# A change to a kernel

A Trainium2 kernel in raw Bass. Each change is traced through the code before it is run; then its result is given, and at the end why.

## The inputs

From the reference program:

~~~python
kernel_name = 'mk_xattn_ffn_d1_seqx_r8_8b2222'
~~~

The reference program's inputs, by name, type and shape:

~~~text
x: float32 [8, 128, 128]
ctx_1024: float32 [8, 120, 128]
L0_xattn_Wq: float32 [128, 128]
L0_xattn_bq: float32 [128]
L0_xattn_Wk: float32 [128, 128]
L0_xattn_bk: float32 [128]
L0_xattn_Wv: float32 [128, 128]
L0_xattn_bv: float32 [128]
L0_ffn_gate_w: float32 [8, 128]
L0_ffn_w1: float32 [8, 512, 128]
L0_ffn_w2: float32 [8, 128, 512]
L0_ffn_w3: float32 [8, 512, 128]
~~~

## The kernel

This version passes the check below.

~~~python
from contextlib import ExitStack
import concourse.bass as bass
from concourse import mybir
F32 = mybir.dt.float32
BF16 = mybir.dt.bfloat16
F16 = mybir.dt.float16
I32 = mybir.dt.int32
U32 = mybir.dt.uint32
ALU = mybir.AluOpType
ACT = mybir.ActivationFunctionType
AX = mybir.AxisListType
P = 128
def build(nc, x, ctxT, small, bv, w1T, w3T, w2T, out):
    B, S, D = x.shape
    C = ctxT.shape[1] // B
    E = small.shape[1] - 3 * D - 2
    H = w1T.shape[1] // E
    HC = H // P
    assert S == P and D == P and E == 8 and 4 * P <= 512 and H == 512
    G, TG = 2, B // 2
    TOK = B * S
    K2 = 2
    NPAIR = K2 * B
    NT = K2 * TOK // P + E + 2
    EPS = 1e-5
    SCALE = float(D) ** -0.5
    DR = D + K2
    tok_rows = nc.dram_tensor("tok_rows", [TOK, DR], F32, kind="Internal").ap()
    with ExitStack() as ctx:
        def sb(name, shape, dt=F32):
            return ctx.enter_context(nc.sbuf_tensor(name, shape, dt))
        def sem(name):
            return ctx.enter_context(nc.semaphore(name))
        bank = [ctx.enter_context(nc.psum_tensor(f"bank{i}", [P, 512], F32)) for i in range(8)]
        x_sb = sb("x_sb", [P, B, D])
        ctxT_sb = sb("ctxT_sb", [P, B, C])
        small_sb = sb("small_sb", [P, 3 * D + E + 2])
        wq_sb, wk_sb, wv_sb = (small_sb[:, c * D:(c + 1) * D] for c in range(3))
        gwT_sb = small_sb[:, 3 * D:3 * D + E]
        bq_sb = small_sb[:, 3 * D + E:3 * D + E + 1]
        bk_sb = small_sb[:, 3 * D + E + 1:3 * D + E + 2]
        bv_sb = sb("bv_sb", [P, D])
        w1_sb = sb("w1_sb", [P, E * H])
        w3_sb = sb("w3_sb", [P, E * H])
        w2_sb = sb("w2_sb", [P, E * H])
        ident = sb("ident", [P, P])
        before = sb("before", [P, P], BF16)
        ones = sb("ones", [P, P], BF16)
        iota_lane = sb("iota_lane", [P, P], BF16)
        iota_tile = sb("iota_tile", [P, NT], I32)
        iota_step = sb("iota_step", [P, E], I32)
        token_id = sb("token_id", [P, B])
        iota_raw = sb("iota_raw", [P, P + B + NT + 1], I32)
        iota_tilef = sb("iota_tilef", [P, NT])
        spare_row = sb("spare_row", [P, 1])
        minus_half = sb("minus_half", [P, B])
        zeros8 = sb("zeros8", [P, E])
        warm = sb("warm", [P, 1])
        stats = sb("stats", [P, 2, B, 6])
        meanvar = sb("meanvar", [P, 2, B, 2])
        vareps = sb("vareps", [P, 2, B])
        rstd = sb("rstd", [P, 2, B])
        xb = sb("xb", [P, B, D])
        xn = sb("xn", [P, B, D])
        xnT = sb("xnT", [P, B, P])
        qT = sb("qT", [P, B, P])
        kT = sb("kT", [P, B, C])
        v_sb = sb("v_sb", [C, B, D])
        smax = sb("smax", [P, B])
        nmax = sb("nmax", [P, B])
        probs = sb("probs", [P, B, C])
        psums = sb("psums", [P, B])
        rsum = sb("rsum", [P, B])
        pT = sb("pT", [C, B, P])
        x1 = sb("x1", [P, B, D])
        tok = sb("tok", [P, B, DR])
        x2n = tok[:, :, 0:D]
        x2nT = sb("x2nT", [P, B, P])
        gate = sb("gate", [P, B, E])
        top = sb("top", [P, B, 8])
        topi = sb("topi", [P, B, 8], U32)
        vdiff = sb("vdiff", [P, B])
        vexp = sb("vexp", [P, B])
        vden = sb("vden", [P, B])
        oh = sb("oh", [P, K2, B, E])
        member = sb("member", [P, B + 1, E], BF16)
        pick = sb("pick", [P, K2, B, E])
        rankf = sb("rankf", [P, K2, B])
        ranki = sb("ranki", [P, K2, B], I32)
        rtile = sb("rtile", [P, K2, B], I32)
        slane = sb("slane", [P, K2, B])
        lane_oh = sb("lane_oh", [P, K2, B, P], F16)
        over = sb("over", [P, E, E])
        ntile = sb("ntile", [P, E])
        tend = sb("tend", [P, E])
        tbase = sb("tbase", [P, E])
        pickt = sb("pickt", [P, K2, B, E])
        ptile = sb("ptile", [P, K2, B])
        stile = sb("stile", [P, K2, B])
        tile_oh = sb("tile_oh", [P, K2, B, 2, NT], F16)
        passed = sb("passed", [P, NT, E])
        expf = sb("expf", [P, NT])
        expc = sb("expc", [P, NT])
        pack2 = sb("pack2", [P, NT // 2])
        expert4 = sb("expert4", [P, NT // 2 - 1], I32)
        tcount = sb("tcount", [P, 1], I32)
        npairs_less3 = sb("npairs_less3", [P, 1], I32)
        slot_id = sb("slot_id", [P, NT])
        second_w = sb("second_w", [P, NT])
        first_w = sb("first_w", [P, NT])
        empty = sb("empty", [P, NT])
        spare = sb("spare", [P, NT])
        gather_id = sb("gather_id", [P, NT], U32)
        add_id = sb("add_id", [P, NT], U32)
        wpart = sb("wpart", [P, NT])
        slot_w = sb("slot_w", [P, NT])
        gid = [sb(f"gid{p}", [P, 1], U32) for p in range(2)]
        aid = [sb(f"aid{p}", [P, 1], U32) for p in range(2)]
        xg = [sb(f"xg{p}", [P, DR]) for p in range(2)]
        xgT = [sb(f"xgT{p}", [P, P]) for p in range(2)]
        sil = [sb(f"sil{p}", [P, H]) for p in range(2)]
        hid = [sb(f"hid{p}", [P, H]) for p in range(2)]
        hidT = [sb(f"hidT{p}", [P, H]) for p in range(2)]
        y_sb = [sb(f"y_sb{p}", [P, D]) for p in range(2)]
        ps_turn, ps_q, ps_k, ps_v, ps_s, ps_pT, ps_av, ps_rank = bank
        ps_gate = [ps_q, ps_k]
        ps_rank = [ps_pT, ps_rank]
        ps_fill = ps_v
        ps_xT, ps_y, ps_hT = bank[0], bank[3], bank[6]
        ps_a, ps_b = [bank[1], bank[2]], [bank[4], bank[5]]
        s_x = [sem(f"s_x_in{g}") for g in range(G)]
        s_small, s_bv = sem("s_small"), sem("s_bv")
        s_ctx = sem("s_ctx")
        s_w1, s_w3, s_w2 = sem("s_w1"), sem("s_w3"), sem("s_w2")
        s_raw = sem("s_raw")
        s_const = sem("s_const")
        s_ones, s_zero, s_warm = sem("s_ones"), sem("s_zero"), sem("s_warm")
        s_stat, s_mv, s_eps, s_rstd, s_xb = (sem(n) for n in ("s_stat", "s_mv", "s_eps", "s_rstd", "s_xb"))
        s_xn, s_x2n = sem("s_xn"), sem("s_x2n")
        s_turn, s_xnT = sem("s_turn"), sem("s_xnT")
        s_q, s_qT, s_k, s_kT, s_v, s_vsb = (sem(n) for n in ("s_q", "s_qT", "s_k", "s_kT", "s_v", "s_vsb"))
        s_score, s_smax, s_nmax, s_probs, s_rsum = (
            sem(n) for n in ("s_score", "s_smax", "s_nmax", "s_probs", "s_rsum"))
        s_pTp, s_pT, s_av, s_x1 = (sem(n) for n in ("s_pTp", "s_pT", "s_av", "s_x1"))
        s_turn2, s_x2nT, s_gate = sem("s_turn2"), sem("s_x2nT"), sem("s_gate")
        s_stored, s_rows = sem("s_stored"), sem("s_rows")
        s_vd, s_ve, s_pw = sem("s_vd"), sem("s_ve"), sem("s_pw")
        s_mem, s_rank, s_route = sem("s_mem"), sem("s_rank"), sem("s_route")
        s_slane, s_tile, s_fill, s_tab, s_ids, s_slot = (
            sem(n) for n in ("s_slane", "s_tile", "s_fill", "s_tab", "s_ids", "s_slot"))
        s_lane = [sem(f"s_lane{g}") for g in range(G)]
        s_ready = sem("s_ready")
        s_gid, s_aid, s_gat = sem("s_gid"), sem("s_aid"), [sem(f"s_gat{p}") for p in range(2)]
        s_xT, s_xgT, s_a, s_b, s_sil, s_hid, s_hT, s_hidT, s_y, s_ysb, s_add = (
            sem(n) for n in ("s_xT", "s_xgT", "s_a", "s_b", "s_sil", "s_hid", "s_hT", "s_hidT",
                             "s_y", "s_ysb", "s_add"))
        s_wpart, s_wsel = sem("s_wpart"), sem("s_wsel")
        def grp(t, g):
            return t[:, g * TG:(g + 1) * TG]
        def pairs_of(eng):
            eng.wait_ge(s_tab, 1)
            return eng.value_load(npairs_less3[0:1, 0:1], min_val=TOK * K2 // P // 2 - 3,
                                  max_val=(NT - 2) // 2 - 3) + 3
        CHOICES = (1, 0)
        def lanes_of(eng, g):
            for c in CHOICES:
                for t in range(g * TG, (g + 1) * TG):
                    eng.tensor_scalar(lane_oh[:, c, t, :], iota_lane[:, :], slane[:, c, t:t + 1], None,
                                      ALU.is_equal).then_inc(s_lane[g], 1)
        block = ctx.enter_context(nc.Block())
        @block.sync
        def _(sp):
            xv = x.rearrange("b s d -> s b d")
            cv = ctxT.rearrange("d (b c) -> d b c", b=B)
            sp.dma_start(grp(x_sb, 0), grp(xv, 0)).then_inc(s_x[0], 16)
            sp.dma_start(small_sb[:, :], small).then_inc(s_small, 16)
            sp.dma_start(ctxT_sb[:, :, :], cv).then_inc(s_ctx, 16)
            sp.dma_start(grp(x_sb, 1), grp(xv, 1)).then_inc(s_x[1], 16)
            sp.dma_start(bv_sb[:, :], bv.rearrange("(o d) -> o d", o=1).broadcast_to([P, D])).then_inc(s_bv, 16)
            half = E * H // 2
            for w_sb, w, s_w in ((w1_sb, w1T, s_w1), (w3_sb, w3T, s_w3), (w2_sb, w2T, s_w2)):
                for c in range(2):
                    sp.dma_start(w_sb[:, c * half:(c + 1) * half], w[:, c * half:(c + 1) * half]).then_inc(s_w, 16)
            rows = tok_rows.rearrange("(b s) d -> s b d", s=S)
            base_rows = out[0:TOK, :].rearrange("(b s) d -> s b d", s=S)
            for g in range(G):
                sp.wait_ge(s_x1, (g + 1) * TG)
                sp.dma_start(grp(base_rows, g), grp(x1, g)).then_inc(s_stored, 16)
            sp.dma_start(out[TOK:TOK + P, :], x1[:, 0, :]).then_inc(s_stored, 16)
            sp.wait_ge(s_x2n, B)
            sp.wait_ge(s_pw, 3)
            sp.dma_start(rows, tok[:, :, :]).then_inc(s_rows, 16)
            sp.wait_ge(s_stored, 48)
            sp.wait_ge(s_rows, 16)
        @block.gpsimd
        def _(pool):
            nc.gpsimd.memset(ident[:, :], 0.0).then_inc(s_raw, 1)
            nc.gpsimd.memset(before[:, :], 1.0).then_inc(s_raw, 1)
            nc.gpsimd.memset(minus_half[:, :], -0.5).then_inc(s_const, 1)
            pool.wait_ge(s_raw, 2)
            nc.gpsimd.affine_select(out=ident[:, :], in_=ident[:, :], compare_op=ALU.not_equal, fill=1.0,
                                    base=0, pattern=[[-1, P]], channel_multiplier=1).then_inc(s_const, 1)
            nc.gpsimd.affine_select(out=before[:, :], in_=before[:, :], compare_op=ALU.is_gt, fill=0.0,
                                    base=0, pattern=[[1, P]], channel_multiplier=-1).then_inc(s_const, 1)
            def rsqrt(n, g):
                k = n * G + g
                pool.wait_ge(s_const, 1)
                pool.wait_ge(s_eps, k + 1)
                nc.gpsimd.tensor_tensor(grp(rstd[:, n], g), grp(vareps[:, n], g), minus_half[:, 0:TG],
                                        ALU.pow).then_inc(s_rstd, 1)
            rsqrt(0, 0)
            for at, n, pattern, b, m in ((0, P, [[1, P]], 0, 0), (P, B, [[P, B]], P, 1),
                                         (P + B, NT, [[1, NT]], 0, 0), (P + B + NT, 1, [[0, 1]], TOK + P, 1)):
                nc.gpsimd.iota(iota_raw[:, at:at + n], pattern=pattern, base=b,
                               channel_multiplier=m).then_inc(s_raw, 1)
            for t, pattern, b, m in ((iota_tile, [[1, NT]], 0, 0), (iota_step, [[P, E]], 0, 0)):
                nc.gpsimd.iota(t[:, :], pattern=pattern, base=b, channel_multiplier=m).then_inc(s_const, 1)
            rsqrt(0, 1)
            pool.wait_ge(s_raw, 6)
            for t, at in ((iota_lane, 0), (token_id, P), (iota_tilef, P + B), (spare_row, P + B + NT)):
                nc.gpsimd.tensor_copy(t[:, :], iota_raw[:, at:at + t.shape[1]]).then_inc(s_const, 1)
            pool.wait_ge(s_bv, 16)
            for g in range(G):
                pool.wait_ge(s_x[g], 16)
                nc.gpsimd.tensor_tensor(grp(xb, g), grp(x_sb, g), bv_sb[:, :].unsqueeze(1).broadcast_to([P, TG, D]),
                                        ALU.add).then_inc(s_xb, 1)
            rsqrt(1, 0)
            rsqrt(1, 1)
            pool.wait_ge(s_slane, 1)
            lanes_of(nc.gpsimd, 0)
            def gather(p, ids):
                pool.wait_ge(s_rows, 16)
                nc.gpsimd.indirect_dma_start(
                    xg[p][:, :], None, tok_rows[:, :],
                    bass.IndirectOffsetOnAxis(ap=ids, axis=0)).then_inc(s_gat[p], 16)
            pool.wait_ge(s_ids, 1)
            for p in range(2):
                gather(p, gather_id[:, p:p + 1])
            def add_tile(i, p, free=True):
                pool.wait_ge(s_ids, 2)
                if free:
                    pool.wait_ge(s_add, 16 * i)
                nc.gpsimd.tensor_copy(aid[p][:, :], add_id[:, bass.ds(i, 1)]).then_inc(s_aid, 1)
                pool.wait_ge(s_ysb, i + 1)
                pool.wait_ge(s_aid, i + 1)
                pool.sem_inc(s_ready, 1)
                nc.gpsimd.indirect_dma_start(
                    out[:, :], bass.IndirectOffsetOnAxis(ap=aid[p][:, 0:1], axis=0), y_sb[p][:, :], None,
                    compute_op=ALU.add).then_inc(s_add, 16)
            def gather_next(i, p, gathers):
                pool.wait_ge(s_gat[p], gathers)
                nc.gpsimd.tensor_copy(gid[p][:, :], gather_id[:, bass.ds(i, 1)]).then_inc(s_gid, 1)
                pool.wait_ge(s_xT, i - 1)
                pool.wait_ge(s_wsel, i - 1)
                pool.wait_ge(s_gid, i - 1)
                pool.sem_inc(s_ready, 1)
                gather(p, gid[p][:, :])
            n = pairs_of(pool)
            gather_next(2, 0, 16)
            gather_next(3, 1, 16)
            pool.wait_ge(s_stored, 48)
            gather_next(4, 0, 32)
            add_tile(0, 0, False)
            with pool.Fori(1, n - 2) as j:
                gather_next(2 * j + 3, 1, 16 * j + 16)
                add_tile(2 * j - 1, 1)
                gather_next(2 * j + 4, 0, 16 * j + 32)
                add_tile(2 * j, 0)
            gather_next(2 * n - 1, 1, 16 * n - 16)
            add_tile(2 * n - 5, 1)
            add_tile(2 * n - 4, 0)
            add_tile(2 * n - 3, 1)
            add_tile(2 * n - 2, 0)
            add_tile(2 * n - 1, 1)
            pool.wait_ge(s_add, 32 * n)
        @block.scalar
        def _(act):
            def copy_kT(g):
                act.wait_ge(s_k, g + 1)
                nc.scalar.activation(grp(kT, g), ps_k[:, 0:TG * C], ACT.Identity,
                                     bias=bk_sb[:, 0:1]).then_inc(s_kT, 1)
            def copy_v(g):
                act.wait_ge(s_v, g + 1)
                nc.scalar.activation(grp(v_sb, g), ps_v[0:C, :], ACT.Copy).then_inc(s_vsb, 1)
            def copy_xnT(g):
                act.wait_ge(s_turn, g + 1)
                nc.scalar.activation(grp(xnT, g), ps_turn[:, :], ACT.Copy).then_inc(s_xnT, 1)
            def copy_qT(g):
                act.wait_ge(s_q, g + 1)
                nc.scalar.activation(grp(qT, g), ps_q[:, :], ACT.Identity,
                                     bias=bq_sb[:, 0:1]).then_inc(s_qT, 1)
            def softmax(g):
                act.wait_ge(s_nmax, g + 1)
                for t in range(g * TG, (g + 1) * TG):
                    k = t % TG
                    ins = nc.scalar.activation(probs[:, t, :], ps_s[:, k * C:(k + 1) * C], ACT.Exp,
                                               bias=nmax[:, t:t + 1], scale=SCALE,
                                               accum_out=psums[:, t:t + 1])
                    ins.then_inc(s_probs, 1)
            def copy_pT(g):
                act.wait_ge(s_pTp, g + 1)
                nc.scalar.activation(grp(pT, g), ps_pT[0:C, :], ACT.Copy).then_inc(s_pT, 1)
            def copy_x2nT(g):
                act.wait_ge(s_turn2, g + 1)
                nc.scalar.activation(grp(x2nT, g), ps_turn[:, :], ACT.Copy).then_inc(s_x2nT, 1)
            act.wait_ge(s_zero, 2)
            nc.scalar.activation(warm[:, :], zeros8[:, 0:1], ACT.Exp).then_inc(s_warm, 1)
            act.wait_ge(s_small, 16)
            copy_kT(0)
            copy_xnT(0)
            copy_kT(1)
            copy_qT(0)
            copy_v(0)
            copy_xnT(1)
            softmax(0)
            copy_pT(0)
            softmax(1)
            copy_pT(1)
            copy_x2nT(0)
            copy_x2nT(1)
            act.wait_ge(s_vd, 1)
            nc.scalar.activation(vexp[:, :], vdiff[:, :], ACT.Exp).then_inc(s_ve, 1)
            act.wait_ge(s_warm, 1)
            nc.scalar.activation(warm[:, :], zeros8[:, 0:1], ACT.Silu).then_inc(s_warm, 1)
            def silu(i, q, free):
                act.wait_ge(s_a, i + 1)
                if free:
                    act.wait_ge(s_hid, i - 1)
                nc.scalar.activation(sil[q][:, :], ps_a[q][:, :], ACT.Silu).then_inc(s_sil, 1)
            def copy_hidT(i, p, free):
                act.wait_ge(s_hT, i + 1)
                if free:
                    act.wait_ge(s_y, i - 1)
                nc.scalar.activation(hidT[p][:, :], ps_hT[:, :], ACT.Copy).then_inc(s_hidT, 1)
            n = pairs_of(act)
            silu(0, 0, False)
            copy_hidT(0, 0, False)
            silu(1, 1, False)
            copy_hidT(1, 1, False)
            silu(2, 0, True)
            with act.Fori(1, n - 1) as j:
                for p in range(2):
                    copy_hidT(2 * j + p, p, True)
                    silu(2 * j + p + 1, 1 - p, True)
            copy_hidT(2 * n - 2, 0, True)
            silu(2 * n - 1, 1, True)
            copy_hidT(2 * n - 1, 1, True)
        @block.vector
        def _(dve):
            dve_ = nc.vector
            dve_.memset(ones[:, :], 1.0).then_inc(s_ones, 1)
            dve_.memset(member[:, B, :], 0.0).then_inc(s_zero, 1)
            dve_.memset(zeros8[:, :], 0.0).then_inc(s_zero, 1)
            def norm_stats(n, g, src):
                k = n * G + g
                for t in range(g * TG, (g + 1) * TG):
                    if n:
                        dve.wait_ge(s_x1, t + 1)
                    ins = dve_.bn_stats(stats[:, n, t, :], src[:, t, :])
                ins.then_inc(s_stat, 1)
                dve.wait_ge(s_stat, k + 1)
                for t in range(g * TG, (g + 1) * TG):
                    ins = dve_.bn_aggr(meanvar[:, n, t, :], stats[:, n, t, :])
                ins.then_inc(s_mv, 1)
                dve.wait_ge(s_mv, k + 1)
                dve_.tensor_scalar(grp(vareps[:, n], g), grp(meanvar[:, n], g)[:, :, 1], EPS, None,
                                   ALU.add).then_inc(s_eps, 1)
            def normalise(n, g, src, dst, s_done):
                dve.wait_ge(s_rstd, n * G + g + 1)
                for t in range(g * TG, (g + 1) * TG):
                    dve_.tensor_scalar(dst[:, t, :], src[:, t, :], meanvar[:, n, t, 0:1],
                                       rstd[:, n, t:t + 1], ALU.subtract, ALU.mult).then_inc(s_done, 1)
            def row_max(g):
                dve.wait_ge(s_score, g + 1)
                dve_.tensor_reduce(grp(smax, g), ps_s[:, 0:TG * C].rearrange("p (t c) -> p t c", t=TG),
                                   AX.X, ALU.max).then_inc(s_smax, 1)
                dve.wait_ge(s_smax, g + 1)
                dve_.tensor_scalar(grp(nmax, g), grp(smax, g), -SCALE, None, ALU.mult).then_inc(s_nmax, 1)
            def row_sum(g):
                dve.wait_ge(s_probs, (g + 1) * TG)
                dve_.reciprocal(grp(rsum, g), grp(psums, g)).then_inc(s_rsum, 1)
            def residual(g):
                dve.wait_ge(s_rsum, g + 1)
                dve.wait_ge(s_av, g + 1)
                dve.wait_ge(s_xb, g + 1)
                for t in range(g * TG, (g + 1) * TG):
                    k = t % TG
                    ins = dve_.scalar_tensor_tensor(out=x1[:, t, :], in0=ps_av[:, k * D:(k + 1) * D],
                                                    scalar=rsum[:, t:t + 1], in1=xb[:, t, :],
                                                    op0=ALU.mult, op1=ALU.add)
                    ins.then_inc(s_x1, 1)
            route = [0]
            def link(ins):
                route[0] += 1
                ins.then_inc(s_route, 1)
                dve.wait_ge(s_route, route[0])
            def of(t, g):
                return t[:, :, g * TG:(g + 1) * TG]
            def top_two(g):
                dve.wait_ge(s_gate, g + 1)
                link(dve_.tensor_copy(grp(gate, g), ps_gate[g][:, 0:TG * E].rearrange("p (t e) -> p t e", t=TG)))
                for t in range(g * TG, (g + 1) * TG):
                    ins = dve_.max(top[:, t, :], gate[:, t, :])
                link(ins)
                for t in range(g * TG, (g + 1) * TG):
                    ins = dve_.max_index(topi[:, t, :], top[:, t, :], gate[:, t, :])
                link(ins)
                link(dve_.tensor_tensor(
                    of(oh, g), iota_tile[:, 0:E].unsqueeze(1).unsqueeze(1).broadcast_to([P, K2, TG, E]),
                    grp(topi, g)[:, :, 0:K2].rearrange("p t c -> p c t").unsqueeze(3).broadcast_to([P, K2, TG, E]),
                    ALU.is_equal))
                dve_.tensor_tensor(grp(member, g), grp(oh[:, 0], g), grp(oh[:, 1], g), ALU.add).then_inc(s_mem, 1)
            def ranks_of(g):
                dve.wait_ge(s_rank, g + 1)
                r = ps_rank[g][:, 0:TG * E].rearrange("p (t e) -> p t e", t=TG)
                for c in range(K2):
                    ins = dve_.tensor_tensor(grp(pick[:, c], g), r, grp(oh[:, c], g), ALU.mult)
                link(ins)
                link(dve_.tensor_reduce(of(rankf, g), of(pick, g), AX.X, ALU.add))
                link(dve_.tensor_copy(of(ranki, g), of(rankf, g)))
                link(dve_.tensor_scalar(of(rtile, g), of(ranki, g), 7, None, ALU.arith_shift_right))
                dve_.scalar_tensor_tensor(out=of(slane, g), in0=of(rtile, g), scalar=float(-P),
                                               in1=of(rankf, g), op0=ALU.mult, op1=ALU.add).then_inc(s_slane, 1)
            dve.wait_ge(s_x[0], 16)
            norm_stats(0, 0, x_sb)
            dve.wait_ge(s_x[1], 16)
            normalise(0, 0, x_sb, xn, s_xn)
            norm_stats(0, 1, x_sb)
            normalise(0, 1, x_sb, xn, s_xn)
            row_max(0)
            dve.wait_ge(s_q, 2)
            dve_.tensor_scalar(grp(qT, 1), ps_q[:, :].rearrange("p (t s) -> p t s", t=TG), bq_sb[:, 0:1], None,
                               ALU.add).then_inc(s_qT, 1)
            dve.wait_ge(s_v, 2)
            dve_.tensor_copy(grp(v_sb, 1), ps_v[0:C, :].rearrange("p (t d) -> p t d", t=TG)).then_inc(s_vsb, 1)
            row_max(1)
            row_sum(0)
            residual(0)
            norm_stats(1, 0, x1)
            row_sum(1)
            residual(1)
            normalise(1, 0, x1, x2n, s_x2n)
            norm_stats(1, 1, x1)
            dve.wait_ge(s_const, 9)
            top_two(0)
            normalise(1, 1, x1, x2n, s_x2n)
            ranks_of(0)
            top_two(1)
            dve_.tensor_tensor(vdiff[:, :], top[:, :, 1], top[:, :, 0], ALU.subtract).then_inc(s_vd, 1)
            dve.wait_ge(s_ve, 1)
            dve_.tensor_scalar(vden[:, :], vexp[:, :], 1.0, None, ALU.add).then_inc(s_pw, 1)
            dve.wait_ge(s_pw, 1)
            dve_.reciprocal(tok[:, :, D], vden[:, :]).then_inc(s_pw, 1)
            dve.wait_ge(s_pw, 2)
            dve_.tensor_tensor(tok[:, :, D + 1], vexp[:, :], tok[:, :, D], ALU.mult).then_inc(s_pw, 1)
            ranks_of(1)
            dve.wait_ge(s_slane, 2)
            count = ps_rank[1][:, TG * E:(TG + 1) * E]
            link(dve_.tensor_tensor(over[:, :, :], count.unsqueeze(2).broadcast_to([P, E, E]),
                                    iota_step[:, :].unsqueeze(1).broadcast_to([P, E, E]), ALU.is_gt))
            link(dve_.tensor_reduce(ntile[:, :], over[:, :, :], AX.X, ALU.add))
            link(dve_.tensor_tensor_scan(tend[:, :], ntile[:, :], zeros8[:, :], 0.0, ALU.add, ALU.add))
            link(dve_.tensor_tensor(tbase[:, :], tend[:, :], ntile[:, :], ALU.subtract))
            link(dve_.tensor_tensor(pickt[:, :, :, :].rearrange("p c t e -> p (c t) e"),
                                    oh[:, :, :, :].rearrange("p c t e -> p (c t) e"),
                                    tbase[:, :].unsqueeze(1).broadcast_to([P, NPAIR, E]), ALU.mult))
            link(dve_.tensor_reduce(ptile[:, :, :], pickt[:, :, :, :], AX.X, ALU.add))
            link(dve_.tensor_tensor(stile[:, :, :], ptile[:, :, :], rtile[:, :, :], ALU.add))
            for c in CHOICES:
                link(dve_.tensor_tensor(tile_oh[:, c, :, 1, :], iota_tilef[:, :].unsqueeze(1).broadcast_to([P, B, NT]),
                                        stile[:, c].unsqueeze(2).broadcast_to([P, B, NT]), ALU.is_equal))
                dve_.tensor_tensor(tile_oh[:, c, :, 0, :], tile_oh[:, c, :, 1, :],
                                   token_id[:, :].unsqueeze(2).broadcast_to([P, B, NT]),
                                   ALU.mult).then_inc(s_tile, 1)
            lanes_of(dve_, 1)
            dve.wait_ge(s_fill, 1)
            dve_.tensor_scalar(gather_id[:, :], ps_fill[:, 0:NT], float(-P), 0.0, ALU.add, ALU.max).then_inc(s_ids, 1)
            link(dve_.tensor_scalar(tcount[:, :], tend[:, E - 1:E], -5.0, None, ALU.add))
            dve_.tensor_scalar(npairs_less3[:, :], tcount[:, :], 1, None, ALU.arith_shift_right).then_inc(s_tab, 1)
            link(dve_.tensor_tensor(passed[:, :, :], tend[:, :].unsqueeze(1).broadcast_to([P, NT, E]),
                                    iota_tile[:, :].unsqueeze(2).broadcast_to([P, NT, E]), ALU.is_le))
            link(dve_.tensor_reduce(expf[:, :], passed[:, :, :], AX.X, ALU.add))
            link(dve_.tensor_scalar(expc[:, :], expf[:, :], float(E - 1), None, ALU.min))
            link(dve_.scalar_tensor_tensor(out=pack2[:, :], in0=expc[:, 1:NT:2], scalar=float(E),
                                           in1=expc[:, 0:NT:2], op0=ALU.mult, op1=ALU.add))
            dve_.scalar_tensor_tensor(out=expert4[:, :], in0=pack2[:, 1:NT // 2], scalar=float(E * E),
                                      in1=pack2[:, 0:NT // 2 - 1], op0=ALU.mult, op1=ALU.add).then_inc(s_tab, 1)
            dve_.tensor_copy(second_w[:, :], ps_fill[:, NT:2 * NT]).then_inc(s_slot, 1)
            link(dve_.tensor_scalar(empty[:, :], ps_fill[:, 0:NT], 0.0, None, ALU.is_equal))
            dve.wait_ge(s_slot, 1)
            dve_.tensor_scalar(first_w[:, :], second_w[:, :], -1.0, 1.0, ALU.mult, ALU.add).then_inc(s_slot, 1)
            link(dve_.tensor_scalar(spare[:, :], empty[:, :], spare_row[:, 0:1], None, ALU.mult))
            link(dve_.scalar_tensor_tensor(out=slot_id[:, :], in0=ps_fill[:, 0:NT], scalar=float(-P),
                                           in1=spare[:, :], op0=ALU.add, op1=ALU.add))
            dve_.tensor_copy(add_id[:, :], slot_id[:, :]).then_inc(s_ids, 1)
            dve.wait_ge(s_slot, 2)
            def copy_xT(i, p, free):
                dve.wait_ge(s_xT, i + 1)
                if free:
                    dve.wait_ge(s_b, i - 1)
                dve_.tensor_copy(xgT[p][:, :], ps_xT[:, 0:P]).then_inc(s_xgT, 1)
            def pick_weight(i, p):
                dve.wait_ge(s_xT, i + 1)
                dve_.tensor_scalar(wpart[:, bass.ds(i, 1)], second_w[:, bass.ds(i, 1)], xg[p][:, D + 1:D + 2], None,
                                   ALU.mult).then_inc(s_wpart, 1)
                dve.wait_ge(s_wpart, i + 1)
                dve_.scalar_tensor_tensor(out=slot_w[:, bass.ds(i, 1)], in0=first_w[:, bass.ds(i, 1)],
                                          scalar=xg[p][:, D:D + 1], in1=wpart[:, bass.ds(i, 1)],
                                          op0=ALU.mult, op1=ALU.add).then_inc(s_wsel, 1)
            def gate_mul(i, p, free):
                dve.wait_ge(s_sil, i + 1)
                dve.wait_ge(s_b, i + 1)
                if free:
                    dve.wait_ge(s_hT, i - 1)
                dve_.tensor_tensor(hid[p][:, :], ps_b[p][:, :], sil[p][:, :], ALU.mult).then_inc(s_hid, 1)
            def weigh(i, p, free):
                dve.wait_ge(s_y, i + 1)
                if free:
                    dve.wait_ge(s_add, 16 * i - 16)
                dve.wait_ge(s_wsel, i + 1)
                dve_.tensor_scalar(y_sb[p][:, :], ps_y[:, 0:D], slot_w[:, bass.ds(i, 1)], None,
                                   ALU.mult).then_inc(s_ysb, 1)
            n = pairs_of(dve)
            copy_xT(0, 0, False)
            pick_weight(0, 0)
            copy_xT(1, 1, False)
            pick_weight(1, 1)
            gate_mul(0, 0, False)
            copy_xT(2, 0, True)
            pick_weight(2, 0)
            gate_mul(1, 1, False)
            weigh(0, 0, False)
            copy_xT(3, 1, True)
            pick_weight(3, 1)
            gate_mul(2, 0, True)
            weigh(1, 1, False)
            with dve.Fori(1, n - 1) as j:
                for p in range(2):
                    i = 2 * j + p
                    copy_xT(i + 2, p, True)
                    pick_weight(i + 2, p)
                    gate_mul(i + 1, 1 - p, True)
                    weigh(i, p, True)
            gate_mul(2 * n - 1, 1, True)
            weigh(2 * n - 2, 0, True)
            weigh(2 * n - 1, 1, True)
        @block.tensor
        def _(pe):
            mm = nc.tensor.matmul
            def keys(g):
                if g:
                    pe.wait_ge(s_kT, g)
                mm(ps_k[:, 0:TG * C], wk_sb, grp(ctxT_sb, g), start=True, stop=True).then_inc(s_k, 1)
            def values(g):
                if g:
                    pe.wait_ge(s_vsb, g)
                for t in range(g * TG, (g + 1) * TG):
                    k = t % TG
                    last = mm(ps_v[0:C, k * D:(k + 1) * D], ctxT_sb[:, t, :], wv_sb, start=True, stop=True)
                last.then_inc(s_v, 1)
            def turn(g, src, s_src, s_free, s_done):
                if s_free is not None:
                    pe.wait_ge(*s_free)
                for t in range(g * TG, (g + 1) * TG):
                    k = t % TG
                    pe.wait_ge(s_src, t + 1)
                    last = nc.tensor.transpose(ps_turn[:, k * P:(k + 1) * P], src[:, t, :], ident[:, :])
                last.then_inc(s_done, 1)
            def queries(g):
                pe.wait_ge(s_xnT, g + 1)
                if g:
                    pe.wait_ge(s_qT, g)
                mm(ps_q[:, :], wq_sb, grp(xnT, g), start=True, stop=True).then_inc(s_q, 1)
            def scores(g):
                pe.wait_ge(s_qT, g + 1)
                pe.wait_ge(s_kT, g + 1)
                if g:
                    pe.wait_ge(s_probs, g * TG)
                for t in range(g * TG, (g + 1) * TG):
                    k = t % TG
                    last = mm(ps_s[:, k * C:(k + 1) * C], qT[:, t, :], kT[:, t, :], start=True, stop=True)
                last.then_inc(s_score, 1)
            def turn_probs(g):
                if g:
                    pe.wait_ge(s_pT, g)
                for t in range(g * TG, (g + 1) * TG):
                    k = t % TG
                    pe.wait_ge(s_probs, t + 1)
                    last = nc.tensor.transpose(ps_pT[0:C, k * P:(k + 1) * P], probs[:, t, :], ident[:, :])
                last.then_inc(s_pTp, 1)
            def attend(g):
                pe.wait_ge(s_pT, g + 1)
                pe.wait_ge(s_vsb, g + 1)
                if g:
                    pe.wait_ge(s_x1, g * TG)
                for t in range(g * TG, (g + 1) * TG):
                    k = t % TG
                    last = mm(ps_av[:, k * D:(k + 1) * D], pT[:, t, :], v_sb[:, t, :], start=True, stop=True)
                last.then_inc(s_av, 1)
            def gates(g):
                pe.wait_ge(s_x2nT, g + 1)
                for t in range(g * TG, (g + 1) * TG):
                    k = t % TG
                    last = mm(ps_gate[g][:, k * E:(k + 1) * E], x2nT[:, t, :], gwT_sb, start=True, stop=True)
                last.then_inc(s_gate, 1)
            def count_before(g):
                pe.wait_ge(s_mem, g + 1)
                nb, lo = TG + g, g * TG
                tiles = TG * G if g else TG - 1
                r = ps_rank[g][:, 0:nb * E].rearrange("p (b e) -> p b e", b=nb)
                mm(r, before[:, :], member[:, lo:lo + nb, :], start=True, stop=False)
                for t in range(tiles):
                    later = max(t + 1 - lo, 0)
                    last = mm(r[:, later:, :], ones[:, :],
                              member[:, t, :].unsqueeze(1).broadcast_to([P, nb - later, E]),
                              start=False, stop=(t == tiles - 1))
                last.then_inc(s_rank, 1)
            def keep_busy(bank, n):
                for _ in range(n):
                    mm(bank[:, :], ones[:, :], ones[:, :].unsqueeze(1).broadcast_to([P, 4, P]),
                       start=True, stop=True)
            pe.wait_ge(s_ones, 1)
            keep_busy(ps_rank[1], 10)
            pe.wait_ge(s_const, 3)
            pe.wait_ge(s_small, 16)
            pe.wait_ge(s_ctx, 16)
            keys(0)
            turn(0, xn, s_xn, None, s_turn)
            keys(1)
            queries(0)
            values(0)
            turn(1, xn, s_xn, (s_xnT, 1), s_turn)
            scores(0)
            queries(1)
            values(1)
            turn_probs(0)
            scores(1)
            attend(0)
            keep_busy(ps_rank[1], 2)
            turn_probs(1)
            attend(1)
            keep_busy(ps_rank[1], 6)
            turn(0, x2n, s_x2n, (s_xnT, 2), s_turn2)
            gates(0)
            keep_busy(ps_rank[1], 8)
            turn(1, x2n, s_x2n, (s_x2nT, 1), s_turn2)
            pe.wait_ge(s_zero, 1)
            pe.wait_ge(s_pT, 2)
            count_before(0)
            gates(1)
            keep_busy(ps_rank[1], 4)
            count_before(1)
            keep_busy(ps_av, 10)
            pe.wait_ge(s_vsb, 2)
            order = [(c, g * TG + k) for g in range(G) for c in CHOICES for k in range(TG)]
            for k, (c, t) in enumerate(order):
                pe.wait_ge(s_tile, CHOICES.index(c) + 1)
                pe.wait_ge(s_lane[k // TG // K2], k % (TG * K2) + 1)
                mine = (1 + c) * NT
                last = mm(ps_fill[:, 0:mine], lane_oh[:, c, t, :],
                          tile_oh[:, c, t, 0:1 + c].rearrange("p a t -> p (a t)"),
                          start=(k == 0), stop=(k == NPAIR - 1))
            last.then_inc(s_fill, 1)
            keep_busy(ps_av, 6)
            def turn_tokens(i, gathers, p, free=True):
                pe.wait_ge(s_gat[p], gathers)
                if free:
                    pe.wait_ge(s_xgT, i)
                nc.tensor.transpose(ps_xT[:, 0:P], xg[p][:, 0:D], ident[:, :]).then_inc(s_xT, 1)
            def first(i, e, p, free):
                pe.wait_ge(s_xgT, i + 1)
                if free:
                    pe.wait_ge(s_sil, i - 1)
                mm(ps_a[p][:, :], xgT[p][:, :], w1_sb[:, bass.ds(e * H, H)], start=True, stop=True)\
                    .then_inc(s_a, 1)
            def second(i, e, p, free):
                if free:
                    pe.wait_ge(s_hid, i - 1)
                mm(ps_b[p][:, :], xgT[p][:, :], w3_sb[:, bass.ds(e * H, H)], start=True, stop=True)\
                    .then_inc(s_b, 1)
            def turn_hidden(i, p, free=True):
                pe.wait_ge(s_hid, i + 1)
                if free:
                    pe.wait_ge(s_hidT, i)
                for c in range(HC):
                    last = nc.tensor.transpose(ps_hT[:, c * P:(c + 1) * P], hid[p][:, c * P:(c + 1) * P], ident[:, :])
                last.then_inc(s_hT, 1)
            def third(i, e, p, free=True):
                pe.wait_ge(s_hidT, i + 1)
                if free:
                    pe.wait_ge(s_ysb, i)
                for c in range(HC):
                    last = mm(ps_y[:, 0:D], hidT[p][:, c * P:(c + 1) * P], w2_sb[:, bass.ds(e * H + c * D, D)],
                              start=(c == 0), stop=(c == HC - 1))
                last.then_inc(s_y, 1)
            def experts_of(j):
                w = pe.value_load(expert4[0:1, bass.ds(j, 1)], min_val=0, max_val=E ** 4 - 1)
                return [w % E, (w // E) % E, (w // E ** 2) % E, w // E ** 3]
            def pair(j, e, free=True, gathered=True):
                for p in range(2):
                    i = 2 * j + p
                    third(i, e[p], p, free or p)
                    first(i + 2, e[p + 2], p, True)
                    turn_hidden(i + 1, 1 - p)
                    if gathered or p == 0:
                        turn_tokens(i + 3, 16 * (j + 2 + p), 1 - p)
                    second(i + 2, e[p + 2], p, True)
            n = pairs_of(pe)
            pe.wait_ge(s_w1, 32)
            pe.wait_ge(s_w3, 32)
            pe.wait_ge(s_w2, 32)
            pe.wait_ge(s_tab, 2)
            e = experts_of(0)
            turn_tokens(0, 16, 0, False)
            first(0, e[0], 0, False)
            turn_tokens(1, 16, 1)
            second(0, e[0], 0, False)
            first(1, e[1], 1, False)
            turn_hidden(0, 0, False)
            turn_tokens(2, 32, 0)
            second(1, e[1], 1, False)
            pair(0, e, free=False)
            with pe.Fori(1, n - 2) as j:
                pair(j, experts_of(j))
            e = experts_of(n - 2)
            pair(n - 2, e, gathered=False)
            third(2 * n - 2, e[2], 0)
            turn_hidden(2 * n - 1, 1)
            third(2 * n - 1, e[3], 1)
def kernel(**inputs):
    import numpy as np
    import concourse.bacc as bacc
    from concourse.bass_utils import run_bass_kernel_spmd
    E, H, D = inputs["L0_ffn_w1"].shape
    P = 128
    arrays = {
        "x": inputs["x"],
        "ctxT": np.transpose(inputs["ctx_1024"], (2, 0, 1)).reshape(D, -1),
        "small": np.concatenate([inputs["L0_xattn_Wq"], inputs["L0_xattn_Wk"], inputs["L0_xattn_Wv"],
                                 np.transpose(inputs["L0_ffn_gate_w"]),
                                 inputs["L0_xattn_bq"][:, None], inputs["L0_xattn_bk"][:, None]], axis=1),
        "bv": inputs["L0_xattn_bv"],
        "w1T": np.transpose(inputs["L0_ffn_w1"], (2, 0, 1)).reshape(D, E * H),
        "w3T": np.transpose(inputs["L0_ffn_w3"], (2, 0, 1)).reshape(D, E * H),
        "w2T": np.transpose(np.reshape(inputs["L0_ffn_w2"], (E, D, H // P, P)), (3, 0, 2, 1)).reshape(P, E * H),
    }
    nc = bacc.Bacc("TRN2", target_bir_lowering=False, num_devices=1)
    feeds, args = {}, []
    for name, a in arrays.items():
        a = np.ascontiguousarray(a)
        feeds[f"in_{name}"] = a
        args.append(nc.dram_tensor(f"in_{name}", a.shape, mybir.dt.from_np(a.dtype), kind="ExternalInput").ap())
    tokens = inputs["x"].shape[0] * inputs["x"].shape[1]
    res = nc.dram_tensor("out_rows", (tokens + P, D), F32, kind="ExternalOutput").ap()
    build(nc, *args, res)
    r = run_bass_kernel_spmd(nc, [feeds], core_ids=[0])
    return r.results[0]["out_rows"][:tokens].reshape(inputs["x"].shape)
~~~

## The check

Each version is built for the chip and then run in the instruction-level simulator with its race detector on. The run must end, and the outputs must be finite and agree with the reference within bounds. A version can fail by a data race, a semaphore race, a deadlock, NaN or inf, wrong values, a read of memory that it has not written, or a refusal by the build. The simulator fills memory that was never written with NaN and refuses most reads of bytes that still belong to an earlier tile.

## Change 1, to the kernel above

~~~diff
--- before.py
+++ after.py
@@ -76,7 +76,6 @@
         tok = sb("tok", [P, B, DR])
         x2n = tok[:, :, 0:D]
         x2nT = sb("x2nT", [P, B, P])
-        gate = sb("gate", [P, B, E])
         top = sb("top", [P, B, 8])
         topi = sb("topi", [P, B, 8], U32)
         vdiff = sb("vdiff", [P, B])
@@ -85,8 +84,7 @@
         oh = sb("oh", [P, K2, B, E])
         member = sb("member", [P, B + 1, E], BF16)
         pick = sb("pick", [P, K2, B, E])
-        rankf = sb("rankf", [P, K2, B])
-        ranki = sb("ranki", [P, K2, B], I32)
+        rank = sb("rank", [P, K2, B], I32)
         rtile = sb("rtile", [P, K2, B], I32)
         slane = sb("slane", [P, K2, B])
         lane_oh = sb("lane_oh", [P, K2, B, P], F16)
@@ -148,7 +146,7 @@
         s_mem, s_rank, s_route = sem("s_mem"), sem("s_rank"), sem("s_route")
         s_slane, s_tile, s_fill, s_tab, s_ids, s_slot = (
             sem(n) for n in ("s_slane", "s_tile", "s_fill", "s_tab", "s_ids", "s_slot"))
-        s_lane = [sem(f"s_lane{g}") for g in range(G)]
+        s_lane_pool, s_lane_dve = sem("s_lane_pool"), sem("s_lane_dve")
         s_ready = sem("s_ready")
         s_gid, s_aid, s_gat = sem("s_gid"), sem("s_aid"), [sem(f"s_gat{p}") for p in range(2)]
         s_xT, s_xgT, s_a, s_b, s_sil, s_hid, s_hT, s_hidT, s_y, s_ysb, s_add = (
@@ -162,11 +160,12 @@
             return eng.value_load(npairs_less3[0:1, 0:1], min_val=TOK * K2 // P // 2 - 3,
                                   max_val=(NT - 2) // 2 - 3) + 3
         CHOICES = (1, 0)
-        def lanes_of(eng, g):
-            for c in CHOICES:
-                for t in range(g * TG, (g + 1) * TG):
-                    eng.tensor_scalar(lane_oh[:, c, t, :], iota_lane[:, :], slane[:, c, t:t + 1], None,
-                                      ALU.is_equal).then_inc(s_lane[g], 1)
+        fills = [[(c, g * TG + k) for c in CHOICES for k in range(TG)] for g in range(G)]
+        NPOOL = 5
+        def lane_one_hots(eng, pairs, s_done):
+            for c, t in pairs:
+                eng.tensor_scalar(lane_oh[:, c, t, :], iota_lane[:, :], slane[:, c, t:t + 1], None,
+                                  ALU.is_equal).then_inc(s_done, 1)
         block = ctx.enter_context(nc.Block())
         @block.sync
         def _(sp):
@@ -227,7 +226,9 @@
             rsqrt(1, 0)
             rsqrt(1, 1)
             pool.wait_ge(s_slane, 1)
-            lanes_of(nc.gpsimd, 0)
+            lane_one_hots(nc.gpsimd, fills[0], s_lane_pool)
+            pool.wait_ge(s_slane, 2)
+            lane_one_hots(nc.gpsimd, fills[1][:NPOOL], s_lane_pool)
             def gather(p, ids):
                 pool.wait_ge(s_rows, 16)
                 nc.gpsimd.indirect_dma_start(
@@ -301,8 +302,11 @@
                 act.wait_ge(s_pTp, g + 1)
                 nc.scalar.activation(grp(pT, g), ps_pT[0:C, :], ACT.Copy).then_inc(s_pT, 1)
             def copy_x2nT(g):
-                act.wait_ge(s_turn2, g + 1)
-                nc.scalar.activation(grp(x2nT, g), ps_turn[:, :], ACT.Copy).then_inc(s_x2nT, 1)
+                for h in range(2):
+                    act.wait_ge(s_turn2, 2 * g + h + 1)
+                    t, w = g * TG + h * TG // 2, TG // 2
+                    nc.scalar.activation(x2nT[:, t:t + w], ps_turn[:, h * w * P:(h + 1) * w * P],
+                                         ACT.Copy).then_inc(s_x2nT, 1)
             act.wait_ge(s_zero, 2)
             nc.scalar.activation(warm[:, :], zeros8[:, 0:1], ACT.Exp).then_inc(s_warm, 1)
             act.wait_ge(s_small, 16)
@@ -390,37 +394,40 @@
                                                     op0=ALU.mult, op1=ALU.add)
                     ins.then_inc(s_x1, 1)
             route = [0]
-            def link(ins):
+            def link(ins, besides=0):
                 route[0] += 1
                 ins.then_inc(s_route, 1)
-                dve.wait_ge(s_route, route[0])
+                dve.wait_ge(s_route, route[0] - besides)
             def of(t, g):
                 return t[:, :, g * TG:(g + 1) * TG]
             def top_two(g):
+                def gate(t):
+                    return ps_gate[g][:, t % TG * E:(t % TG + 1) * E]
                 dve.wait_ge(s_gate, g + 1)
-                link(dve_.tensor_copy(grp(gate, g), ps_gate[g][:, 0:TG * E].rearrange("p (t e) -> p t e", t=TG)))
-                for t in range(g * TG, (g + 1) * TG):
-                    ins = dve_.max(top[:, t, :], gate[:, t, :])
+                for t in range(g * TG, (g + 1) * TG):
+                    ins = dve_.max(top[:, t, :], gate(t))
                 link(ins)
                 for t in range(g * TG, (g + 1) * TG):
-                    ins = dve_.max_index(topi[:, t, :], top[:, t, :], gate[:, t, :])
+                    ins = dve_.max_index(topi[:, t, :], top[:, t, :], gate(t))
                 link(ins)
                 link(dve_.tensor_tensor(
                     of(oh, g), iota_tile[:, 0:E].unsqueeze(1).unsqueeze(1).broadcast_to([P, K2, TG, E]),
                     grp(topi, g)[:, :, 0:K2].rearrange("p t c -> p c t").unsqueeze(3).broadcast_to([P, K2, TG, E]),
                     ALU.is_equal))
                 dve_.tensor_tensor(grp(member, g), grp(oh[:, 0], g), grp(oh[:, 1], g), ALU.add).then_inc(s_mem, 1)
-            def ranks_of(g):
-                dve.wait_ge(s_rank, g + 1)
+            def own_counts(g):
                 r = ps_rank[g][:, 0:TG * E].rearrange("p (t e) -> p t e", t=TG)
                 for c in range(K2):
                     ins = dve_.tensor_tensor(grp(pick[:, c], g), r, grp(oh[:, c], g), ALU.mult)
-                link(ins)
-                link(dve_.tensor_reduce(of(rankf, g), of(pick, g), AX.X, ALU.add))
-                link(dve_.tensor_copy(of(ranki, g), of(rankf, g)))
-                link(dve_.tensor_scalar(of(rtile, g), of(ranki, g), 7, None, ALU.arith_shift_right))
-                dve_.scalar_tensor_tensor(out=of(slane, g), in0=of(rtile, g), scalar=float(-P),
-                                               in1=of(rankf, g), op0=ALU.mult, op1=ALU.add).then_inc(s_slane, 1)
+                return ins
+            def rank_of(g):
+                with nc.allow_low_precision("whole numbers below 2048"):
+                    return dve_.tensor_reduce(of(rank, g), of(pick, g), AX.X, ALU.add)
+            def rank_tile(g):
+                return dve_.tensor_scalar(of(rtile, g), of(rank, g), 7, None, ALU.arith_shift_right)
+            def rank_lane(g):
+                return dve_.scalar_tensor_tensor(out=of(slane, g), in0=of(rtile, g), scalar=float(-P),
+                                                 in1=of(rank, g), op0=ALU.mult, op1=ALU.add)
             dve.wait_ge(s_x[0], 16)
             norm_stats(0, 0, x_sb)
             dve.wait_ge(s_x[1], 16)
@@ -444,7 +451,11 @@
             dve.wait_ge(s_const, 9)
             top_two(0)
             normalise(1, 1, x1, x2n, s_x2n)
-            ranks_of(0)
+            dve.wait_ge(s_rank, 1)
+            link(own_counts(0))
+            link(rank_of(0))
+            link(rank_tile(0))
+            rank_lane(0).then_inc(s_slane, 1)
             top_two(1)
             dve_.tensor_tensor(vdiff[:, :], top[:, :, 1], top[:, :, 0], ALU.subtract).then_inc(s_vd, 1)
             dve.wait_ge(s_ve, 1)
@@ -453,13 +464,17 @@
             dve_.reciprocal(tok[:, :, D], vden[:, :]).then_inc(s_pw, 1)
             dve.wait_ge(s_pw, 2)
             dve_.tensor_tensor(tok[:, :, D + 1], vexp[:, :], tok[:, :, D], ALU.mult).then_inc(s_pw, 1)
-            ranks_of(1)
-            dve.wait_ge(s_slane, 2)
+            dve.wait_ge(s_rank, 2)
             count = ps_rank[1][:, TG * E:(TG + 1) * E]
+            link(own_counts(1))
             link(dve_.tensor_tensor(over[:, :, :], count.unsqueeze(2).broadcast_to([P, E, E]),
-                                    iota_step[:, :].unsqueeze(1).broadcast_to([P, E, E]), ALU.is_gt))
-            link(dve_.tensor_reduce(ntile[:, :], over[:, :, :], AX.X, ALU.add))
-            link(dve_.tensor_tensor_scan(tend[:, :], ntile[:, :], zeros8[:, :], 0.0, ALU.add, ALU.add))
+                                    iota_step[:, :].unsqueeze(1).broadcast_to([P, E, E]), ALU.is_gt), besides=1)
+            link(rank_of(1), besides=1)
+            link(dve_.tensor_reduce(ntile[:, :], over[:, :, :], AX.X, ALU.add), besides=1)
+            link(rank_tile(1), besides=1)
+            link(dve_.tensor_tensor_scan(tend[:, :], ntile[:, :], zeros8[:, :], 0.0, ALU.add, ALU.add), besides=1)
+            rank_lane(1).then_inc(s_slane, 1)
+            dve.wait_ge(s_route, route[0])
             link(dve_.tensor_tensor(tbase[:, :], tend[:, :], ntile[:, :], ALU.subtract))
             link(dve_.tensor_tensor(pickt[:, :, :, :].rearrange("p c t e -> p (c t) e"),
                                     oh[:, :, :, :].rearrange("p c t e -> p (c t) e"),
@@ -472,11 +487,12 @@
                 dve_.tensor_tensor(tile_oh[:, c, :, 0, :], tile_oh[:, c, :, 1, :],
                                    token_id[:, :].unsqueeze(2).broadcast_to([P, B, NT]),
                                    ALU.mult).then_inc(s_tile, 1)
-            lanes_of(dve_, 1)
+            dve.wait_ge(s_slane, 2)
+            lane_one_hots(dve_, fills[1][NPOOL:], s_lane_dve)
+            link(dve_.tensor_scalar(tcount[:, :], tend[:, E - 1:E], -5.0, None, ALU.add))
+            dve_.tensor_scalar(npairs_less3[:, :], tcount[:, :], 1, None, ALU.arith_shift_right).then_inc(s_tab, 1)
             dve.wait_ge(s_fill, 1)
             dve_.tensor_scalar(gather_id[:, :], ps_fill[:, 0:NT], float(-P), 0.0, ALU.add, ALU.max).then_inc(s_ids, 1)
-            link(dve_.tensor_scalar(tcount[:, :], tend[:, E - 1:E], -5.0, None, ALU.add))
-            dve_.tensor_scalar(npairs_less3[:, :], tcount[:, :], 1, None, ALU.arith_shift_right).then_inc(s_tab, 1)
             link(dve_.tensor_tensor(passed[:, :, :], tend[:, :].unsqueeze(1).broadcast_to([P, NT, E]),
                                     iota_tile[:, :].unsqueeze(2).broadcast_to([P, NT, E]), ALU.is_le))
             link(dve_.tensor_reduce(expf[:, :], passed[:, :, :], AX.X, ALU.add))
@@ -558,14 +574,15 @@
                     k = t % TG
                     last = mm(ps_v[0:C, k * D:(k + 1) * D], ctxT_sb[:, t, :], wv_sb, start=True, stop=True)
                 last.then_inc(s_v, 1)
-            def turn(g, src, s_src, s_free, s_done):
+            def turn(g, src, s_src, s_free, s_done, parts=1):
                 if s_free is not None:
                     pe.wait_ge(*s_free)
                 for t in range(g * TG, (g + 1) * TG):
                     k = t % TG
                     pe.wait_ge(s_src, t + 1)
-                    last = nc.tensor.transpose(ps_turn[:, k * P:(k + 1) * P], src[:, t, :], ident[:, :])
-                last.then_inc(s_done, 1)
+                    ins = nc.tensor.transpose(ps_turn[:, k * P:(k + 1) * P], src[:, t, :], ident[:, :])
+                    if (k + 1) % (TG // parts) == 0:
+                        ins.then_inc(s_done, 1)
             def queries(g):
                 pe.wait_ge(s_xnT, g + 1)
                 if g:
@@ -598,9 +615,9 @@
                     last = mm(ps_av[:, k * D:(k + 1) * D], pT[:, t, :], v_sb[:, t, :], start=True, stop=True)
                 last.then_inc(s_av, 1)
             def gates(g):
-                pe.wait_ge(s_x2nT, g + 1)
                 for t in range(g * TG, (g + 1) * TG):
                     k = t % TG
+                    pe.wait_ge(s_x2nT, 2 * g + k * 2 // TG + 1)
                     last = mm(ps_gate[g][:, k * E:(k + 1) * E], x2nT[:, t, :], gwT_sb, start=True, stop=True)
                 last.then_inc(s_gate, 1)
             def count_before(g):
@@ -640,10 +657,10 @@
             turn_probs(1)
             attend(1)
             keep_busy(ps_rank[1], 6)
-            turn(0, x2n, s_x2n, (s_xnT, 2), s_turn2)
+            turn(0, x2n, s_x2n, (s_xnT, 2), s_turn2, parts=2)
             gates(0)
             keep_busy(ps_rank[1], 8)
-            turn(1, x2n, s_x2n, (s_x2nT, 1), s_turn2)
+            turn(1, x2n, s_x2n, (s_x2nT, 2), s_turn2, parts=2)
             pe.wait_ge(s_zero, 1)
             pe.wait_ge(s_pT, 2)
             count_before(0)
@@ -652,10 +669,13 @@
             count_before(1)
             keep_busy(ps_av, 10)
             pe.wait_ge(s_vsb, 2)
-            order = [(c, g * TG + k) for g in range(G) for c in CHOICES for k in range(TG)]
+            order = fills[0] + fills[1]
             for k, (c, t) in enumerate(order):
                 pe.wait_ge(s_tile, CHOICES.index(c) + 1)
-                pe.wait_ge(s_lane[k // TG // K2], k % (TG * K2) + 1)
+                if k < len(fills[0]) + NPOOL:
+                    pe.wait_ge(s_lane_pool, k + 1)
+                else:
+                    pe.wait_ge(s_lane_dve, k + 1 - len(fills[0]) - NPOOL)
                 mine = (1 + c) * NT
                 last = mm(ps_fill[:, 0:mine], lane_oh[:, c, t, :],
                           tile_oh[:, c, t, 0:1 + c].rearrange("p a t -> p (a t)"),
~~~

### Trace

1. The hunks, in order.
- `gate` removed; `rankf` and `ranki` become one I32 `rank` [P, K2, B].
- `s_lane[g]` becomes `s_lane_pool`, `s_lane_dve`; `fills` lists (c, t) per group; `NPOOL = 5`.
- GpSimd also builds `lane_oh` for `fills[1][:5]` after `s_slane >= 2`.
- `copy_x2nT` copies `ps_turn` (bank 0) in two halves, so `s_turn2` and `s_x2nT` count two per group.
- `link` gains `besides`; `top_two` reads `ps_gate[g]` (banks 1, 2) directly; `ranks_of` is split in four; group 1's chain is interleaved with the tile chain.
- `tcount`, `npairs_less3` move above the `s_fill` wait.
- `turn` gains `parts`; `gates` waits per half; the fill loop waits on the two new semaphores.

2. Sizes. `queries` writes `ps_q[:, :]`, 512 columns, from `grp(xnT, g)`, TG*128 columns, so TG = 4, B = 8, TOK = 1024, NT = 16 + 8 + 2 = 26. Each `fills[g]` has 8 pairs. SBUF shrinks.

3. Halved turn, TensorE side, `turn(0, x2n, s_x2n, (s_xnT, 2), s_turn2, parts=2)`, TG // parts = 2. After `s_xnT >= 2`:
- k=0: waits `s_x2n >= 1`, writes `ps_turn[:, 0:128]`, no increment.
- k=1: waits `s_x2n >= 2`, writes 128:256, `s_turn2` becomes 1.
- k=2: waits `s_x2n >= 3`, writes 256:384.
- k=3: waits `s_x2n >= 4`, writes 384:512, `s_turn2` becomes 2.
With parts=1, as for `xn`, the increment falls on k=3 only, the last transpose, which matches the waits `s_turn >= g + 1`.

4. Halved turn, ScalarE side, `copy_x2nT(0)`. `h * TG // 2` is (h*4)//2, w = 2. At h=0 it waits `s_turn2 >= 1` and reads `ps_turn[:, 0:256]` into `x2nT[:, 0:2]`. At h=1 it waits `s_turn2 >= 2` and reads 256:512 into `x2nT[:, 2:4]`. By address each read follows its writes, given the Trainium skill, TensorE: Matmul & The Clock Gate, which states that matmuls start and end in program order, a transpose being a matmul. Group 1 waits for 3 and 4 and fills `x2nT[:, 4:6]`, `[6:8]`.

5. Is the h=0 read ordered against the transposes k=2 and k=3? `ps_turn` is `bank[0]`, [128, 512] fp32, 2048 bytes per partition: one bank. Bytes 0:1024 are read by ScalarE and bytes 1024:2048 are written by TensorE, both over all 128 partitions, so all four quadrants. The only waits ahead of k=2 and k=3 are `s_xnT >= 2`, met by the earlier `xnT` copies, and `s_x2n >= 3`, `>= 4`, which VectorE's `normalise(1, 0, ...)` raises with no dependence on `s_x2nT`. The only wait ahead of the h=0 copy is `s_turn2 >= 1`, posted by k=1. TensorE first looks at `s_x2nT` in `gates(0)`, after k=3. No line orders the ScalarE read of bank 0 before or after the k=2, k=3 writes. The Trainium skill, PSUM — Partial Sum Buffer, states that a TensorE write and a ScalarE read of one bank and quadrant collide even at disjoint columns, and that PSUM is to be guarded by bank, not by address. This is an unordered pair on bank 0, present in the semaphore structure on every schedule. Group 1 repeats it: `s_turn2 >= 3` releases the copy while k=2, k=3 write.

6. Reuse of bank 0 between groups. `turn(1, ...)` waits `s_x2nT >= 2`, posted by group 0's second copy; `gates(0)` has also waited for 1 and 2. Both reads are over before the overwrite. The later `ps_xT` write follows `gates(1)`'s wait for `s_x2nT >= 4`.

7. `gates(g)`: `2*g + k*2 // TG + 1` gives 1, 1, 2, 2 for g=0 and 3, 3, 4, 4 for g=1, the halves holding `x2nT[:, t]`. `s_gate` rides on the last matmul.

8. `top_two` from PSUM. `t % TG * E` is (t % 4)*8, columns 0:8 to 24:32, those `gates` wrote, read after `s_gate >= g + 1`. `max` has one PSUM input; `max_index` has `top` in SBUF and one PSUM input, on VectorE, which may read PSUM. Do later writes to banks 1 and 2 meet these reads? `ps_a` writes them in `first`, after the fill loop's `s_tile` waits, which come after the `link` on `max_index`. The removed copy took only its own `link` with it. Whether the builder accepts `max` from PSUM is not printed.

9. Group 0 ranks. `s_rank >= 1`, then `pick`, `rank`, `rtile` each linked, and `slane` posts `s_slane` 1. `rank` is first written by `rank_of`, values below 2048, exact in the fp32 ALU; `allow_low_precision` covers the I32 reduce output. `rank_lane` now takes two I32 inputs.

10. Group 1 chain. Before it `route[0]` is 3 + 3 + 3 = 9.
- `own_counts` 10, wait 10.
- `over` 11, wait 10; `rank_of` needs 10. It is 12, wait 11.
- `ntile` needs `over`, 11: met. It is 13, wait 12.
- `rank_tile` needs 12: met. It is 14, wait 13.
- `tend` needs `ntile`, 13: met. It is 15, wait 14.
- `rank_lane` needs `rtile`, 14: met. Then `wait_ge(s_route, 15)` before `tbase` reads `tend`.
These waits pass with one incrementer outstanding, so they rely on VectorE posting in issue order; its queue is strict FIFO, and a count of 11 reached by 12 ahead of 11 is the residual doubt. `count` is read after `s_rank >= 2`.

11. Lanes. GpSimd writes `fills[0]` (8 increments), then (1,4), (1,5), (1,6), (1,7), (0,4) after `s_slane >= 2`: `s_lane_pool` ends at 13. VectorE writes (0,5), (0,6), (0,7) after `dve.wait_ge(s_slane, 2)`: `s_lane_dve` ends at 3. TensorE at k=0 waits pool 1, k=8 pool 9, k=12 pool 13, k=13 dve 1, k=15 dve 3. All 16 slices are written once. No cycle: `s_slane` 2 precedes everything VectorE waits on from the fill, and GpSimd's `s_ids` wait follows its lanes.

12. Moved `tcount`. It reads `tend`, complete at route 15, and is linked before `npairs_less3`, still the first `s_tab` increment. `pairs_of` comes after `s_ids` or `s_fill` on GpSimd, VectorE and TensorE; ScalarE enters earlier, and `silu` holds at `s_a >= 1`.

13. Weighing. Counts, indices and first writes close in steps 3, 4, 6, 7 and 9 to 12. The unordered bank 0 pair of step 5 exists on every schedule and comes at the second turn, ahead of the routing chain whose doubt in step 10 is only possible. The printed lines show no illegal operand. The run should stop on a PSUM bank conflict between `copy_x2nT`'s first half and the transposes k=2, k=3.

Verdict before the run: it fails with a data race (chance of passing: 10 in 100).

### Result

The version failed with a data race.

~~~text
PsumBankConflict: PSUM bank conflict (core 0): Activation READ(bank0) and the earlier PE WRITE(bank0) both use PSUM bank 0, partitions 0-31, and nothing orders them: the earlier instruction is PE instruction #65 and engine Activation is only synchronized with PE instructions through #64.
Prior Instruction I-984 :  PE Matmult wait:S[s_x2n]>=3 out=[dt.float32@bank0_set+256:[[512, 128], [1, 128]]] in=[dt.float32@ident_set:[[128, 128], [1, 128]], dt.float32@tok_set+260:[[1040, 128], [1, 128]]] start_tensor_calc=True stop_tensor_calc=True is_transpose=True tile_size=(128, 128) tile_position=(0, 0) 
Current Instruction I-409 : ACT Activation wait:S[s_turn2]>=1 out=[dt.float32@x2nT_set:[[1024, 128], [1, 256]]] in=[dt.float32@bank0_set:[[512, 128], [1, 256]], 0, 1, 0] func=ActivationFunctionType.Copy  update:S[s_x2nT]++1
~~~

## Trying a fix

Step 5 found it: PE #65, `s_x2n>=3`, is transpose k=2 at column 256 of bank 0; the Activation with `s_turn2>=1` reads columns 0 to 255, synchronised only through #64, k=1. Separate banks, `ps_turn` and the drained `ps_s`, keep the halves overlapping and cover both groups.

~~~diff
--- before.py
+++ after.py
@@ -306,5 +306,5 @@
                     act.wait_ge(s_turn2, 2 * g + h + 1)
                     t, w = g * TG + h * TG // 2, TG // 2
-                    nc.scalar.activation(x2nT[:, t:t + w], ps_turn[:, h * w * P:(h + 1) * w * P],
+                    nc.scalar.activation(x2nT[:, t:t + w], (ps_turn, ps_s)[h][:, h * w * P:(h + 1) * w * P],
                                          ACT.Copy).then_inc(s_x2nT, 1)
             act.wait_ge(s_zero, 2)
@@ -581,5 +581,6 @@
                     k = t % TG
                     pe.wait_ge(s_src, t + 1)
-                    ins = nc.tensor.transpose(ps_turn[:, k * P:(k + 1) * P], src[:, t, :], ident[:, :])
+                    to = (ps_turn, ps_s)[k * parts // TG]
+                    ins = nc.tensor.transpose(to[:, k * P:(k + 1) * P], src[:, t, :], ident[:, :])
                     if (k + 1) % (TG // parts) == 0:
                         ins.then_inc(s_done, 1)
~~~

The first copy reads bank 0 while k=2 and k=3 write bank 4. Bank 4 is free: `turn_probs(1)` waited for all eight `s_probs`. `turn(1, ...)` waits for both copies, and `gates(1)` waits for `s_x2nT >= 4` before `ps_b[0]` reuses bank 4. With `parts=1` everything stays in `ps_turn`. No count or space total changes. The remaining risk is a fault that this one hid: `max` from PSUM, the I32 reduce or the `besides` waits. Chance of passing: 86 in 100.

The patched version passed the check.

The run confirms that the half copies no longer meet an unordered write to their bank, in both groups, and that the direct PSUM reads and the `besides=1` waits pass this check; the patched version was not run on a chip. The patch cures the fault, adds no wait and gives up no half-copy overlap. Bank 3 would have served too: `attend(1)` waited for `s_vsb >= 2`. No run tested the other hunks alone.

## Why change 1 failed

The deciding rule, from the Trainium skill, PSUM — Partial Sum Buffer: two engines on one bank and quadrant must be ordered, even at disjoint columns. In the original kernel `last.then_inc(s_done, 1)` released the copy only after all four transposes. A run on the chip would go wrong where the accesses overlap in time: that page reports error status 1004 and mostly wrong data for the colliding reader.

The trace in hindsight. The forecast before the first run was right, and step 5 decided it. Step 8 left open whether the builder accepts `max` from PSUM; the failing run got past the build, and the patched version keeps those lines and passes. Step 10's doubt about the `besides=1` waits is settled for the checker only: the patched version keeps that chain. Step 5's repeat for group 1 was not reported, since the run stopped at group 0; the patch removes it too.

To carry over. When a PSUM evacuation is split so that an early part is copied while TensorE still writes a later part, check which bank each part lies in. Disjoint columns of one bank and quadrant still need an order between the engines.
